# A change to a kernel

A Trainium2 kernel in raw Bass. Each change is traced through the code before it is run; then its result is given, and at the end why.

## The inputs

From the reference program:

~~~python
kernel_name = 'mk_gnn_preln_d2_gnn_r16_832a70'
~~~

The reference program's inputs, by name, type and shape:

~~~text
x: float32 [1250, 512]
src: int32 [21250]
dst: int32 [21250]
L0_gnn_W: float32 [512, 512]
L0_gnn_b_w: float32 [512]
L0_gnn_a: float32 [1024]
L0_gnn_b_a: float32 []
L1_gnn_gate_W: float32 [512, 4]
L1_gnn_gate_b: float32 [4]
L1_gnn_Wl: float32 [4, 2, 512, 512]
L1_gnn_bl: float32 [4, 2, 512]
L1_gnn_Wr: float32 [4, 2, 512, 512]
~~~

## The kernel

This version passes the check below. Parts that the changes do not touch are left out, as marked.

~~~python
from contextlib import ExitStack
import concourse.bass as bass
from concourse import mybir
F32 = mybir.dt.float32
F32R = mybir.dt.float32r
BF16 = mybir.dt.bfloat16
F16 = mybir.dt.float16
I32 = mybir.dt.int32
ALU = mybir.AluOpType
ACT = mybir.ActivationFunctionType
AX = mybir.AxisListType
class Signal:
    def __init__(self, sem, start=0):
        self.sem, self.start = sem, start
    def __call__(self, base, k=0, R=0):
        return self.sem, base + (self.start + k - R)
def gnn_kernel(nc, x, src, dst, W0, b_w, a_vec, b_a, gate_W, gate_b, Wl, bl, Wr, out):
    N, D = x.shape
    E = src.shape[0]
    NE = Wl.shape[0]
    P = 125
    T = N // P
    KC = D // 128
    NCH = E // P
    CR = 32
    CG = -(-NCH // CR)
    CU = 8
    NU = -(-NCH // CU)
# ... lines 29 to 36 left out
    NP = T // 2
    Q = 2 * P
# ... lines 39 to 41 left out
    S = 128
# ... lines 43 to 45 left out
    assert N == T * P and D == KC * 128 and E == NCH * P and NCH == NG * G
# ... lines 47 to 51 left out
    with ctx:
        base = ctx.enter_context(nc.sbuf_tensor("arena", [128, 212800], mybir.dt.uint8))
        origin = 16512
        def at(name, shape, dt, offset):
            return nc.alloc_sbuf_tensor_at(name, shape, dt, offset=origin + offset)
        R1, R2, R3, R4, R5 = 50016, 90976, 130976, 170976, 191456
# ... lines 58 to 68 left out
        ident = keep("ident", [128, 128], F32)
        ones = keep("ones", [128, 128], F32)
# ... lines 71 to 75 left out
        ba_c = keep("ba_c", [P, 1], F32)
# ... lines 77 to 94 left out
        nat_hi = at("nat_hi", [P, T, D], F32R, R1)
        nat_lo = at("nat_lo", [P, T, D], F32R, R1 + 20480)
        xs = at("xs", [P, T, D], F32, R4)
# ... lines 98 to 105 left out
        wbase_i = at("wbase_i", [P, NW], I32, 20672)
        q_i = at("q_i", [2 * CR + 1, P], I32, 20896)
        q_f = at("q_f", [2 * CR + 1, P], F32, 21408)
# ... lines 109 to 115 stand in the diff
        g_c2 = at("g_c2", [NW, NCH], F32, 30816)
        g_it = at("g_it", [NW, NCH], F32, 31520)
        g_it_i = at("g_it_i", [NW, NCH], I32, 32224)
# ... lines 119 to 128 left out
        W0_hi = at("W0_hi", [128, KC, D], F32R, o3)
        W0_lo = at("W0_lo", [128, KC, D], F32R, o3 + 8192)
        h_f = at("h_f", [P, D], F32, o3 + 16384)
# ... lines 132 to 135 left out
        W0_f = at("W0_f", [128, KC, D], F32, 34016)
        o4 = [R5]
        def early(name, shape, dt):
            size = 4 if dt != F16 else 2
            for n in shape[1:]:
                size *= n
            t = at(name, shape, dt, o4[0])
            o4[0] += (size + 31) // 32 * 32
            return t
        e_gc = early("e_gc", [P, CG * CR], F32)
        iota_h = early("iota_h", [P, WT], F16)
        wbase = early("wbase", [P, NW], F32)
# ... lines 148 to 162 stand in the diff
        diag = early("diag", [P, 8, P], F32)
        assert o4[0] <= R5 + 12032
        row_low = at("row_low", [P, N], F32, R2)
# ... lines 166 to 181 left out
        h2_f = at("h2_f", [P, T, D], F32, R3)
# ... lines 183 to 185 left out
        ag1 = at("ag1", [P, 4, D], F32, R4 + 8192)
# ... lines 187 to 192 left out
        raw = at("raw", [128, KC, D], F32, R4)
        he_t = at("he_t", [P, 4, D], F32, R4 + 8192)
        assert W1_at[1] + 16384 <= R2 and R4 + 16384 <= W1_at[0] and W1_at[0] + 16384 <= row_at
        b1_b = at("b1_b", [P, 2, D], F32, row_at)
# ... lines 197 to 230 left out
        hrow = [at(f"hrow_{k}", [S, D], F32, 162624 + 2048 * k) for k in range(4)]
        assert 162624 + 4 * 2048 <= R4
        b2_b = at("b2_b", [S, NE, D], F32, R4)
        tg = [at(f"tg_{k}", [S, D], F32, 179168 + 2048 * k) for k in range(3)]
        tm = at("tm", [S, D], F32, 185312)
        CTl = at("CTl", [P, T, S], F32R, 187360)
        heT_b, aggT_b = (at(n, [128, 2, KC, S], F32R, 192480 + 4096 * k) for k, n in enumerate(("heT", "aggT")))
        agn = at("agn", [S, D], F32, 200672)
# ... lines 239 to 244 left out
        t_d = nc.dram_tensor("t_d", [NE, P, T, D], F32).ap()
        rec_d = nc.dram_tensor("rec_d", [NT * S, 8], F32).ap()
        ps = ctx.enter_context(nc.psum_tensor("ps", [128, 8, 512], F32))
        def signals(names, start=0):
            return [Signal(ctx.enter_context(nc.semaphore(n)), start) for n in names.split()]
        pad_ready, edges_in, x_in, w0_in, vec_in, small_in, gw_in, ct_out, x2_out, rest_in = signals(
            "pad_ready edges_in x_in w0_in vec_in small_in gw_in ct_out x2_out rest_in")
# ... lines 252 to 272 left out
             "q_consts row_made sel_ready sel2_ready q_ready square_ready hot_made hot_ready rows_ready rows_turned cols_ready spans_ready "
             "spans_spread n_ready n_summed tab_f_ready tab_turned tab_ready")
        column_ready, step_ready, more_ready, batch_done, flag_ready = signals(
# ... lines 276 to 285 stand in the diff
         stats_ready) = signals(
            "low_ready zl_ready ze_ready pf_ready ph_ready pl_ready p_used summed den_done rden_ready x2_ready "
            "stats_ready")
# ... lines 289 to 323 left out
        def f32(ap):
            return ap.bitcast(F32)
# ... lines 326 to 329 left out
        QN = N // Q
# ... lines 331 to 352 left out
        def _(sp):
# ... lines 354 to 357 left out
            sp.dma_start(gb_b[:], gate_b.partition_broadcast(P)).then_inc(vec_in.sem, 16)
# ... lines 359 to 362 left out
            sp.wait_ge(*sd_spread(3))
            sp.dma_start(gw_f[:], gate_W.rearrange("(c k) e -> k c e", k=128)).then_inc(gw_in.sem, 16)
            with sp.Fori(0, QN) as q:
# ... lines 366 to 373 left out
            def load_b1(x):
                sp.dma_start(b1_b[:, x % 2, :], bl[LE[x], 0, :].partition_broadcast(P)).then_inc(b1_in.sem, 16)
# ... lines 376 to 389 left out
            for x in range(NE):
# ... lines 391 to 398 left out
                else:
                    for p, e in enumerate(PO):
                        sp.dma_start(b2_b[:, p, :], bl[e, 1, :].partition_broadcast(S)).then_inc(b2_in.sem, 16)
# ... lines 402 to 430 left out
        def _(pool):
            g = nc.gpsimd
            step = [0]
            def link(ins):
                step[0] += 1
                ins.then_inc(pool_step.sem, 1)
                pool.wait_ge(*pool_step(step[0]))
# ... lines 438 to 444 left out
            link(g.memset(ident[:], 0.0))
            g.affine_select(out=ident[:], in_=ident[:], compare_op=ALU.not_equal, fill=1.0, base=0,
                            pattern=[[-1, 128]], channel_multiplier=1).then_inc(consts.sem, 1)
            link(g.memset(ones[:], 1.0))
# ... lines 449 to 458 stand in the diff
            link(g.iota(g_it_i[:], pattern=[[1, NCH]], base=0, channel_multiplier=0))
            g.tensor_copy(g_it[:], g_it_i[:]).then_inc(consts.sem, 1)
# ... lines 461 to 467 left out
            g.memset(tab_b[:], 0).then_inc(consts.sem, 1)
            link(g.memset(spark[:], 0.0))
# ... lines 470 to 478 stand in the diff
                for k, n in enumerate(AGG_ORDER):
                    if k > 0:
# ... lines 481 to 483 left out
                    g.tensor_tensor(rest[:], f32(rest[:]), f32(CT_hi[:, :, n * P:(n + 1) * P]), ALU.subtract
                                    ).then_inc(rest_ready.sem, 1)
            pool.wait_ge(*c_out(64 * QN))
# ... lines 487 to 522 left out
            pool.wait_ge(*c_out(64 * QN))
# ... lines 524 to 549 left out
        def _(act):
            a = nc.scalar
            def copy(o, i):
                return a.activation(o, i, ACT.Copy)
            act.sem_inc(window_out.sem, window_out.start)
            edges_of(act, 1, dst)
            act.dma_start(W0_f[:], W0.rearrange("(c k) d -> k c d", k=128)).then_inc(w0_in.sem, 16)
# ... lines 557 to 587 left out
            def product_high(t):
                act.wait_ge(*hw_done(t + 1))
                copy(nat_hi[:, t, :], ps[0:P, 6, :]).then_inc(hw_hi_ready.sem, 1)
            def turned_high0(b):
# ... lines 592 to 594 left out
                copy(hT_hi[:], ps[:, 5, 0:KC * P].rearrange("p (c n) -> p c n", n=P)).then_inc(hT_hi_ready.sem, 1)
            def windows_out(b):
                act.wait_ge(*batch_done(b + 1))
                for k in range(BW):
                    copy(CT[:, :, (b * BW + k) * W:(b * BW + k + 1) * W], ps[0:P, k, 0:WT].rearrange(
                        "p (i t) -> p t i", t=T)).then_inc(window_out.sem, 1)
            for u in range(NU):
                hot_columns(u)
                if u == 3:
                    act.wait_ge(*rows_turned(1))
                    copy(e_gc[:], ps[0:P, 7, 0:CG * CR]).then_inc(cols_ready.sem, 1)
                if u == 9:
# ... lines 607 to 615 stand in the diff
                if u == 18:
                    act.wait_ge(*var_ready(1))
                    a.activation(std[:], std[:], ACT.Sqrt).then_inc(std_ready.sem, 1)
                    act.wait_ge(*norm_ready(1))
                    norm(0)
            for b in range(T):
                if b > 0:
                    product_high(b - 1)
# ... lines 624 to 629 left out
                windows_out(b)
            def row_out(k):
                act.wait_ge(*sd_spread(k + 1))
# ... lines 633 to 639 stand in the diff
                if g >= RA:
                    act.wait_ge(*pf_ready(g + 1 - RA))
                for m in range(2):
                    s = g % NP * 2 + m
                    last = a.activation(z_e[:, n, m, :], z_l[:, n, m, :], ACT.Exp, bias=s_low[:, s:s + 1])
                last.then_inc(ze_ready.sem, 1)
            def weights_high(g):
# ... lines 647 to 651 left out
                copy(p_hi[:, n], p_f[:, n]).then_inc(ph_ready.sem, 1)
            def counts_out(q, r):
# ... lines 654 to 657 left out
                a.activation(c_nat[:, r // 3, r % 3 * 4 * P:(r % 3 * 4 + n) * P], ps[0:P, 6 + r % 2, 0:n * P],
                             ACT.Copy, accum_out=deg_part[:, q * 6 + r:q * 6 + r + 1]).then_inc(c_nat_ready.sem, 1)
            for g in range(NP * QN + 3):
                if g < NP * QN:
# ... lines 662 to 667 stand in the diff
                    for r in range(6):
                        if NP * q + (r + 2) // 2 + 3 == g:
                            counts_out(q, r)
            act.wait_ge(*gw_in(16))
            copy(gw[:, :, 0:NE], gw_f[:]).then_inc(gw_hi_ready.sem, 1)
# ... lines 673 to 680 left out
            act.wait_ge(*c_out(64 * QN - 64))
            for t in range(2):
                norm2(t)
            act.wait_ge(*p_used(NP * QN))
            for t in range(T):
                act.wait_ge(*h2_ready(t + 1))
                copy(nat_hi[:, t, :], h2_f[:, t, :]).then_inc(h2_hi_ready.sem, 1)
# ... lines 688 to 692 left out
                copy(h2T_hi[:, :, t * P:(t + 1) * P], ps[:, 6 + t % 2, 0:KC * P].rearrange("p (c n) -> p c n", n=P)
# ... lines 694 to 704 left out
            def mean1_high(i):
                t = AGG_ORDER[i]
                act.wait_ge(*ag1_turned(i + 1))
                if i == 0:
                    act.wait_ge(*turned2(T))
                    act.wait_ge(*c_out(64 * QN))
                    act.wait_ge(*h2_lo_ready(T))
                copy(agT_hi[:, :, t * P:(t + 1) * P], ps[:, AGG_TURN[i], 0:KC * P].rearrange("p (c n) -> p c n", n=P)
# ... lines 713 to 718 left out
            def load_second(x):
                if x > 0:
                    act.wait_ge(*w2_out(16 * x))
                for k, w in enumerate((Wl, Wr)):
                    act.dma_start(f32(W2[:, k * KC:(k + 1) * KC, D:]), w[LE[x], 1].rearrange("(c k) d -> k c d", k=128)
                                  ).then_inc(w2_raw_in.sem, 16)
            def cut_high(x, k):
# ... lines 726 to 730 left out
                for c in range(KC):
                    if k < 2:
                        last = copy(W1[k][:, c, 0:D], raw[:, c, :])
                    else:
                        w = W2[:, (k - 2) * KC + c, :]
                        last = copy(w[:, 0:D], f32(w[:, D:]))
                    last.then_inc(w_hi_ready.sem, 1)
            def hidden(x, g):
                for t in GROUPS[g]:
# ... lines 740 to 742 left out
                    a.activation(HE[:, t, 0:D], he_t[:, (x * T + t) % 4, :], ACT.Relu).then_inc(he_hi_ready.sem, 1)
# ... lines 744 to 791 left out
            def mean_high(i):
                act.wait_ge(*agg_turned(i + 1))
                copy(aggT[0], ps[:, 5, :].rearrange("p (c n) -> p c n", n=S)
# ... lines 795 to 805 left out
        def _(dve):
            v = nc.vector
            step = [0]
            def link(ins):
                step[0] += 1
                ins.then_inc(dve_step.sem, 1)
                dve.wait_ge(*dve_step(step[0]))
# ... lines 813 to 815 left out
            v.tensor_scalar(q_row[0:CR, :], q_f[0:CR, :], 2.0, None, ALU.mult)
            v.memset(q_row[CR:2 * CR, :], -1.0)
            link(v.tensor_tensor(q_f[2 * CR:, :], q_f[2 * CR:, :], q_f[2 * CR:, :], ALU.mult))
            link(v.tensor_scalar(q_row[2 * CR:, :], q_f[2 * CR:, :], -1.0, 1.0, ALU.mult, ALU.add))
            dve.sem_inc(row_made.sem, 1)
            dve.wait_ge(*q_consts(2))
            for k in range(2):
                c = slice(8 * k, 8 * k + 8)
                v.tensor_tensor(q_sel[:, c, :], q_row[:].unsqueeze(1).broadcast_to([2 * CR + 1, 8, P]),
                                q_at[:, c].unsqueeze(2).broadcast_to([2 * CR + 1, 8, P]), ALU.mult
# ... lines 826 to 828 left out
            link(v.tensor_scalar(e_t[:], e_i[:, 0], 1.0 / P, -0.496, ALU.mult, ALU.add))
            link(v.tensor_scalar(e_t[:], e_t[:], MAGIC, MAGIC, ALU.add, ALU.subtract))
            v.scalar_tensor_tensor(e_q[0:CR, :, :], e_t[:], float(-P), e_src[:], ALU.mult, ALU.add).then_inc(q_ready.sem, 1)
# ... lines 832 to 834 left out
            dve.wait_ge(*consts(CONSTS))
            v.tensor_tensor(e_dg[:], ident[0:CR, 0:CR].unsqueeze(1).broadcast_to([CR, 2 * CG, CR]),
                            e_mm[:].rearrange("p a g -> p (a g)").unsqueeze(2).broadcast_to([CR, 2 * CG, CR]),
# ... lines 838 to 843 stand in the diff
            v.scalar_tensor_tensor(g_c1[:], g_hit[:], -1000.0, g_it[:], ALU.mult, ALU.add)
            link(v.scalar_tensor_tensor(g_c2[:], g_it[:], 1.0, g_hit[:], ALU.add, ALU.mult))
            v.tensor_reduce(tab_f[:, 0:1], g_c1[:], AX.X, ALU.min)
            link(v.tensor_reduce(hi1[:], g_c2[:], AX.X, ALU.max))
            link(v.tensor_scalar(tab_f[:, 0:1], tab_f[:, 0:1], 1000.0, None, ALU.add))
            link(v.tensor_tensor(cnt[:], hi1[:], tab_f[:, 0:1], ALU.subtract))
            link(v.tensor_scalar(cnt[:], cnt[:], 1.0, float(1 / G), ALU.max, ALU.mult))
            link(v.tensor_scalar(g_b[:, 0:NG], g_it[:, 0:NG], cnt[:], -0.05, ALU.subtract, ALU.is_lt))
            link(v.tensor_reduce(tab_f[:, 1:2], g_b[:, 0:NG], AX.X, ALU.add))
            link(v.tensor_scalar(top[:], tab_f[:, 1:2], float(-G), float(NCH), ALU.mult, ALU.add))
# ... lines 854 to 859 left out
            link(v.tensor_scalar(fl_f[:, 1:2], fl_f[:, 0:1], 1.0, float(G * P), ALU.add, ALU.mult))
# ... lines 861 to 863 left out
            v.tensor_copy(tab_b[0:1, :, 0:BW], ps[0:1, 7, 4:4 + NW].rearrange("o (b k) -> o b k", k=BW))
            link(v.tensor_reduce(tab_m[:], ps[0:1, 7, 4 + NW:4 + 2 * NW].rearrange("o (b k) -> o b k", k=BW),
                                 AX.X, ALU.max))
# ... lines 867 to 875 stand in the diff
            link(last)
            for t in range(T):
                last = v.bn_aggr(x_mv[:, t, :], x_stats[:, t, :])
            link(last)
            v.tensor_scalar(std[:], x_mv[:, :, 1], EPS, None, ALU.add).then_inc(var_ready.sem, 1)
# ... lines 881 to 893 stand in the diff
            dve.wait_ge(*vec_in(16))
            def one_hots(slot, w, first):
                for k in range(G):
                    last = v.tensor_scalar(onehot_g[:, slot, k, :], iota_h[:], wbase[:, bass.ds(w, 1)],
                                           e_gc[:, bass.ds(first + k, 1)], ALU.subtract, ALU.is_equal)
                return last
            def product_low(t):
                dve.wait_ge(*hw_hi_ready(t + 1))
                v.tensor_tensor(nat_lo[:, t, :], ps[0:P, 6, :], f32(nat_hi[:, t, :]), ALU.subtract).then_inc(hw_lo_ready.sem, 1)
            def turned_low0(b):
                dve.wait_ge(*hT_hi_ready(b + 1))
                v.tensor_tensor(hT_lo[:], ps[:, 5, 0:KC * P].rearrange("p (c n) -> p c n", n=P), f32(hT_hi[:]),
                                ALU.subtract).then_inc(hT_lo_ready.sem, 1)
            def tile_and_batch(b):
# ... lines 908 to 920 left out
                if b > 0:
                    product_low(b - 1)
# ... lines 923 to 938 left out
            def spread_out(k):
                t, n = 4 * k, SPREAD[k]
                to = t % 8
                v.tensor_tensor(diag[:, to:to + n, :], ident[0:P, 0:P].unsqueeze(1).broadcast_to([P, n, P]),
                                s_both[:, t:t + n, 0].unsqueeze(2).broadcast_to([P, n, P]), ALU.mult
                                ).then_inc(sd_ready.sem, 1)
            dve.wait_ge(*flag_ready(1))
            for b in range(T):
                tile_and_batch(b)
                if b == T - 1:
                    spread_out(0)
                    spread_out(1)
            dve.wait_ge(*batch_done(T))
            source_sums(T - 2, 2)
            v.tensor_scalar(s_low[:], s_both[:, :, 1], s_add[:], SLOPE, ALU.add, ALU.mult).then_inc(low_ready.sem, 1)
            v.tensor_scalar(s_rest[:], s_both[:, :, 1], s_add[:], 1.0 - SLOPE, ALU.add, ALU.mult).then_inc(low_ready.sem, 1)
            def scaled_row(q):
                dve.wait_ge(*row_ready(q // 2 + 1))
                n = slice(q * Q, (q + 1) * Q)
                v.tensor_scalar(row_low[:, n], row[0:P, n], SLOPE, None, ALU.mult).then_inc(low_ready.sem, 1)
            def attended(q):
# ... lines 960 to 965 left out
                for i in range(2):
                    v.scalar_tensor_tensor(xs[:, q * 2 + i, :], ps[0:P, q % 2 * 2 + i, :], rden[:, i:i + 1],
                                           xs[:, q * 2 + i, :], ALU.mult, ALU.add).then_inc(x2_ready.sem, 1)
# ... lines 969 to 971 left out
            def columns(g):
                return slice(g // NP * Q, (g // NP + 1) * Q)
            def arguments(g):
# ... lines 975 to 977 left out
                for m in range(2):
                    s = g % NP * 2 + m
# ... lines 980 to 982 left out
            def sums_of(g):
                return g // NP * (NP - 1) + max(g % NP, 1)
            def weights(g):
                n, s = g % RA, g % NP * 2
                if g % NP == 0:
                    dve.wait_ge(*window_out((g // NP + 1) * 2 * BW))
                dve.wait_ge(*ze_ready(g + 1))
                if g >= RA:
                    dve.wait_ge(*pl_ready(g + 1 - RA))
                    dve.wait_ge(*summed(sums_of(g - RA)))
                v.scalar_tensor_tensor(p_f[:, n], z_e[:, n], P_MAX, CT[:, s:s + 2, columns(g)], ALU.min, ALU.mult
                                       ).then_inc(pf_ready.sem, 1)
            def sum_up(g):
                q, j, n = g // NP, g % NP, g % RA
# ... lines 997 to 1004 left out
            def weights_low(g):
# ... lines 1006 to 1009 left out
                v.tensor_tensor(p_lo[:, n], p_f[:, n], f32(p_hi[:, n]), ALU.subtract).then_inc(pl_ready.sem, 1)
            scaled_row(0)
            dve.wait_ge(*low_ready(3))
            for g in range(NP * QN + 2):
                if g < NP * QN:
# ... lines 1015 to 1024 stand in the diff
                    scaled_row(g // NP + 1)
# ... lines 1026 to 1031 stand in the diff
                for t in range(n.start, n.stop):
                    last = v.bn_aggr(x_mv[:, t, :], x_stats[:, t, :])
                link(last)
                v.tensor_scalar(std[:, n], x_mv[:, n, 1], EPS, None, ALU.add).then_inc(var2_ready.sem, 1)
            def scaled(k, n):
                dve.wait_ge(*std2_ready(k + 1))
                link(v.reciprocal(rstd[:, n], std[:, n]))
                v.scalar_tensor_tensor(shift[:, n], x_mv[:, n, 0], -1.0, rstd[:, n], ALU.mult, ALU.mult
                                       ).then_inc(norm2_ready.sem, 1)
            early, late = slice(0, T - 2), slice(T - 2, T)
            dve.wait_ge(*stats_ready(T - 2))
            normed(0, early)
            with dve.If(counts_beyond(dve)):
                dve.wait_ge(*ct_out(16))
            dve.wait_ge(*c_turned(6 * QN))
            def counts_high(t):
                v.tensor_copy(CT_hi[:, t, :], CT[:, t, :]).then_inc(ct_hi_ready.sem, 1)
            dve.wait_ge(*pf_ready(NP * QN))
            counts_high(0)
            scaled(0, early)
            attended(QN - 1)
# ... lines 1053 to 1055 left out
            v.tensor_tensor(gw[:, :, NE:], gw_f[:], f32(gw[:, :, 0:NE]), ALU.subtract).then_inc(gw_lo_ready.sem, 1)
            counts_high(1)
            dve.wait_ge(*c_nat_ready(6 * QN))
# ... lines 1059 to 1061 left out
            for t in range(T):
                dve.wait_ge(*h2_hi_ready(t + 1))
                v.tensor_tensor(nat_lo[:, t, :], h2_f[:, t, :], f32(nat_hi[:, t, :]), ALU.subtract
# ... lines 1065 to 1070 left out
                v.tensor_tensor(h2T_lo[:, :, t * P:(t + 1) * P], ps[:, 6 + t % 2, 0:KC * P].rearrange(
                    "p (c n) -> p c n", n=P), f32(h2T_hi[:, :, t * P:(t + 1) * P]), ALU.subtract
# ... lines 1073 to 1075 left out
            link(v.tensor_tensor(lg_s[:], both[:, :, 0], gb_b[:].unsqueeze(1).broadcast_to([P, T, NE]), ALU.add))
            link(v.tensor_tensor(lg[:], lg_s[:], both[:, :, 1], ALU.add))
            dve.sem_inc(logits_out.sem, 1)
            def over_experts(ap):
                return ap.unsqueeze(2).broadcast_to([P, T, NE])
            link(v.tensor_reduce(lg_m[:], lg[:], AX.X, ALU.max))
            v.tensor_tensor(lg_s[:], lg[:], over_experts(lg_m[:]), ALU.subtract).then_inc(lg_s_ready.sem, 1)
            def mean1_low(i):
                t = AGG_ORDER[i]
                dve.wait_ge(*agT_hi_ready(i + 1))
                v.tensor_tensor(agT_lo[:, :, t * P:(t + 1) * P], ps[:, AGG_TURN[i], 0:KC * P].rearrange(
                    "p (c n) -> p c n", n=P), f32(agT_hi[:, :, t * P:(t + 1) * P]), ALU.subtract
# ... lines 1088 to 1090 left out
            def cut_low(x, k):
                for c in range(KC):
                    w = W1[k][:, c, :] if k < 2 else W2[:, (k - 2) * KC + c, :]
                    whole = raw[:, c, :] if k < 2 else f32(w[:, D:])
                    dve.wait_ge(*w_hi_ready(KC * cut_number(x, k) + c + 1))
                    v.tensor_tensor(w[:, D:], whole, f32(w[:, 0:D]), ALU.subtract).then_inc(w_lo_ready.sem, 1)
# ... lines 1097 to 1100 left out
            link(v.tensor_tensor(lg[:], lg_e[:], over_experts(lg_r[:]), ALU.mult))
# ... lines 1102 to 1104 left out
            for e in range(NE):
                for f in range(e + 1, NE):
                    link(v.tensor_tensor(cmp[:], lg[:, :, e], lg[:, :, f], ALU.is_ge))
                    v.tensor_tensor(rank[:, :, e], rank[:, :, e], cmp[:], ALU.subtract)
                    link(v.tensor_tensor(rank[:, :, f], rank[:, :, f], cmp[:], ALU.add))
            link(v.scalar_tensor_tensor(gates[:], rank[:], 1.5, lg[:], ALU.is_lt, ALU.mult))
# ... lines 1111 to 1115 left out
            def hidden(x, g):
# ... lines 1117 to 1124 left out
                def low(t):
                    n = x * T + t
                    dve.wait_ge(*he_hi_ready(n + 1))
                    v.scalar_tensor_tensor(HE[:, t, D:], he_t[:, n % 4, :], 0.0, f32(HE[:, t, 0:D]), ALU.max,
                                           ALU.subtract).then_inc(he_lo_ready.sem, 1)
# ... lines 1130 to 1138 left out
            def places():
# ... lines 1140 to 1153 left out
                link(v.tensor_tensor(base_e[:], end_e[:], nt_e[:], ALU.subtract))
                link(v.tensor_scalar(base_e[:], base_e[:], float(S), None, ALU.mult))
                link(v.tensor_tensor(place[:], place[:], before, ALU.add))
                link(v.tensor_tensor(place[:], place[:], base_e[:].unsqueeze(1).broadcast_to([P, T, NE]), ALU.add))
            def tables():
# ... lines 1159 to 1163 left out
                link(v.tensor_scalar(tile_h[:], tile_e[:], 2.0, -2.0, ALU.is_ge, ALU.mult))
                v.tensor_tensor(tab_t[:, 0:NT, 0], tile_e[:], tile_h[:], ALU.add)
                v.tensor_scalar(tab_t[:, 0:NT, 1], tile_e[:], 32.0 * T, 1.0, ALU.mult, ALU.add)
                v.tensor_scalar(tab_t[:, 0:NT, 2], tile_e[:], 32.0 * KC, 1.0, ALU.mult, ALU.add)
                link(v.tensor_copy(tab_t[:, 0:NT, 4], tile_e[:]))
                link(v.tensor_scalar(tile_h[:], tile_f[0:1, 0:NT], end_e[0:1, PO[0]:PO[0] + 1],
                                     nt_e[0:1, PO[0]:PO[0] + 1], ALU.is_ge, ALU.mult))
                for e in PO[1:-1]:
                    link(v.tensor_scalar(tile_e[:], tile_f[0:1, 0:NT], end_e[0:1, e:e + 1], nt_e[0:1, e:e + 1],
                                         ALU.is_ge, ALU.mult))
                    link(v.tensor_tensor(tile_h[:], tile_h[:], tile_e[:], ALU.add))
                v.tensor_scalar(tab_t[:, 0:NT, 3], tile_h[:], 16.0, 16.0, ALU.mult, ALU.max)
                v.tensor_scalar(tab_t[:, NT, 0:2], end_e[0:1, PO[0]:PO[0] + 2], 1.0, None, ALU.add).then_inc(table_ready.sem, 1)
            def records():
# ... lines 1178 to 1180 left out
                for k in range(2):
                    link(v.scalar_tensor_tensor(picked[:], nth[:], float(k + 1), mask[:], ALU.is_equal, ALU.mult))
                    v.tensor_tensor(prod[0][:], picked[:], place[:], ALU.mult)
                    v.tensor_tensor(prod[1][:], picked[:], gates[:], ALU.mult)
                    link(v.tensor_tensor(prod[2][:], picked[:], first_e[:].unsqueeze(1).broadcast_to([P, T, NE]),
                                         ALU.mult))
# ... lines 1187 to 1199 left out
            def counts_in(i):
# ... lines 1201 to 1206 left out
                with dve.If(beyond):
# ... lines 1208 to 1210 left out
                    for r, n in enumerate(TURNS):
                        v.tensor_tensor(CTl[:, 4 * r:4 * r + n, :], ps[0:P, r, 0:n * S].rearrange(
                            "p (c n) -> p c n", n=S), f32(CTs[:, 4 * r:4 * r + n, :]), ALU.subtract
# ... lines 1214 to 1230 left out
            def turned_low(i):
                dve.wait_ge(*heT_hi_ready(i + 1))
                v.scalar_tensor_tensor(heT[1], ps[:, 3, :].rearrange("p (c n) -> p c n", n=S), 0.0,
                                       f32(heT[0]), ALU.max, ALU.subtract).then_inc(heT_lo_ready.sem, 1)
            def mean_low(i):
                dve.wait_ge(*aggT_hi_ready(i + 1))
                v.tensor_tensor(aggT[1], ps[:, 5, :].rearrange("p (c n) -> p c n", n=S), f32(aggT[0]),
                                ALU.subtract).then_inc(aggT_lo_ready.sem, 1)
# ... lines 1239 to 1259 left out
        def _(pe):
            mm = nc.tensor.matmul
            for s in (step_used, more_used, tiles_done):
                pe.sem_inc(s.sem, s.start)
            def three(o, l_hi, l_lo, r_hi, r_lo, start, stop):
                mm(o, l_hi, r_hi, start=start, stop=False)
                mm(o, l_hi, r_lo, start=False, stop=False)
                return mm(o, l_lo, r_hi, start=False, stop=stop)
            def hot_block(u):
# ... lines 1269 to 1278 left out
                for h in range(2):
                    n = min(CU // 2, NCH - u * CU - h * CU // 2)
                    if n > 0:
                        c = slice(m + h * CU // 2, m + h * CU // 2 + n)
# ... lines 1283 to 1301 stand in the diff
                mm(ps[0:NW, 6, 0:2 * CG * CR], ones[0:CR, 0:NW], e_dg[:].rearrange("p a c -> p (a c)"), start=True,
                   stop=True).then_inc(spans_spread.sem, 1)
            def turn_edges():
                pe.wait_ge(*rows_ready(1))
                for g in range(CG):
                    last = nc.tensor.transpose(ps[0:P, 7, g * CR:(g + 1) * CR], e_g[:, g, :], ident[0:CR, 0:CR])
                last.then_inc(rows_turned.sem, 1)
            def sum_tables():
                pe.wait_ge(*n_ready(1))
                pe.wait_ge(*cols_ready(1))
                mm(ps[0:NW, 7, 0:1], tri[:], tab_f[:, 1:2], start=True, stop=True).then_inc(n_summed.sem, 1)
                pe.wait_ge(*tab_f_ready(1))
                for k in range(3):
                    last = mm(ps[0:1, 7, 4 + k * NW:4 + (k + 1) * NW], tab_f[:, k:k + 1], ident[0:NW, 0:NW], start=True,
                              stop=True)
                last.then_inc(tab_turned.sem, 1)
            for u in range(NU):
                hot_block(u)
                if u == 2:
                    spread_spans()
                if u == 3:
# ... lines 1323 to 1342 stand in the diff
                              onehot_g[:, slot, j, :], start=opens and j == 0, stop=j == G - 1,
                              skip_group_check=True)
                return last
            def spread(k):
                pe.wait_ge(*sd_ready(k + 1))
                n, to = SPREAD[k], 4 * k % 8
                mm(ps[0:P, SPREAD_BANKS[k], 0:n * P], ones[0:P, 0:P], diag[:, to:to + n, :].rearrange("p a c -> p (a c)"),
                   start=True, stop=True).then_inc(sd_spread.sem, 1)
            def tile_and_batch(b):
# ... lines 1352 to 1355 left out
                else:
                    pe.wait_ge(*wa_ready(2))
                    pe.wait_ge(*tab_ready(1))
                pe.wait_ge(*h_ready(b + 1))
                for c in range(KC):
                    last = nc.tensor.transpose(ps[:, 5, c * P:(c + 1) * P], h_f[:, c * 128:(c + 1) * 128],
                                               ident[0:P, 0:P])
# ... lines 1363 to 1377 left out
                for c in range(KC):
                    first = mm(o, hT_hi[:, c], wa[:, c], start=c == 0, stop=False, skip_group_check=True)
                    if c == 0:
                        first.then_inc(batch_done.sem, 1)
                    last = mm(o, hT_lo[:, c], wa[:, c], start=False, stop=c == KC - 1, skip_group_check=True)
# ... lines 1383 to 1388 left out
                mm(o, ones_2[:], bw_2[:], start=True, stop=False)
                for c in range(KC):
                    mm(o, hT_hi[:, c], W0_hi[:, c], start=False, stop=False)
                    mm(o, hT_hi[:, c], W0_lo[:, c], start=False, stop=False)
                    last = mm(o, hT_lo[:, c], W0_hi[:, c], start=False, stop=c == KC - 1)
                last.then_inc(hw_done.sem, 1)
            pe.wait_ge(*hot_ready(NU))
            pe.wait_ge(*w0_lo_ready(1))
            pe.wait_ge(*bw_lo_ready(1))
# ... lines 1398 to 1401 left out
            def weight_sums(q):
                pe.wait_ge(*summed((q + 1) * (NP - 1)))
                for i in range(2):
                    for m in range(2):
                        last = mm(ps[0:P, 4 + q % 2, 2 * i:2 * i + 2], p_sums[q % 2][:, m, i * P:(i + 1) * P], ones[0:P, 0:2],
                                  start=m == 0, stop=m == 1, skip_group_check=True)
                last.then_inc(den_done.sem, 1)
            def turn_counts(q, r):
# ... lines 1410 to 1413 left out
                for k in range(n):
                    t = r % 3 * 4 + k
                    last = nc.tensor.transpose(ps[0:P, 6 + r % 2, k * P:(k + 1) * P],
                                               CT[:, t, q * Q + r // 3 * P:q * Q + r // 3 * P + P], ident[0:P, 0:P])
                last.then_inc(c_turned.sem, 1)
            def weighted_sums(q):
                for j in range(NP):
                    g = q * NP + j
# ... lines 1422 to 1437 left out
            for q in range(QN):
# ... lines 1439 to 1446 left out
            weight_sums(QN - 1)
            def turn2(t):
                pe.wait_ge(*h2_ready(t + 1))
                if t < 2:
                    pe.wait_ge(*c_nat_ready(6 * QN))
                else:
                    pe.wait_ge(*h2T_lo_ready(t - 1))
                for c in range(KC):
                    last = nc.tensor.transpose(ps[:, 6 + t % 2, c * P:(c + 1) * P], h2_f[:, t, c * 128:(c + 1) * 128],
                                               ident[0:P, 0:P])
                last.then_inc(turned2.sem, 1)
            def logits(t):
# ... lines 1459 to 1461 left out
                for c in range(KC):
                    mm(o, h2T_hi[:, c, n], gw[:, c], start=c == 0, stop=False, skip_group_check=True)
                    last = mm(o, h2T_lo[:, c, n], gw[:, c], start=False, stop=c == KC - 1, skip_group_check=True)
                last.then_inc(logits_done.sem, 1)
            def neighbours1(t, k):
                if t == T - 1:
                    with pe.If(beyond):
                        for n in AGG[k]:
                            pe.wait_ge(*rest_ready(AGG_ORDER.index(n) + 1))
                            for u in range(T):
                                mm(ps[0:P, AGG_BANK[n], :], rest[:, u, :], nat_hi[:, u, :], start=False, stop=False)
                                last = mm(ps[0:P, AGG_BANK[n], :], rest[:, u, :], nat_lo[:, u, :], start=False,
                                          stop=False)
                            last.then_inc(rest_used.sem, 1)
                for n in (6, 7, 8, 9, 5) if k == 1 and t == 0 else AGG[k]:
# ... lines 1477 to 1483 left out
                    mm(o, count, nat_hi[:, t, :], start=t == 0, stop=False)
                    last = mm(o, count, nat_lo[:, t, :], start=False, stop=t == T - 1)
                    if t == T - 1:
                        last.then_inc(ag_done.sem, 1)
            def turn_means1(i):
# ... lines 1489 to 1491 left out
                for c in range(KC):
                    last = nc.tensor.transpose(ps[:, AGG_TURN[i], c * P:(c + 1) * P], ag1[:, i % 4, c * 128:(c + 1) * 128],
                                               ident[0:P, 0:P])
# ... lines 1495 to 1499 left out
            for t in range(T):
                pe.wait_ge(*h2_lo_ready(t + 1))
                pe.wait_ge(*ct_hi_ready(t + 1))
                if t == 0:
                    pe.wait_ge(*x2_ready(2 * QN))
# ... lines 1505 to 1542 left out
            for x in range(NE):
                for g, tiles in enumerate(GROUPS):
# ... lines 1545 to 1555 left out
                    if x == 0 and g == 0:
# ... lines 1557 to 1559 left out
                        mm(ps[0:P, 7, 64:64 + T * NE], ones[0:P, 0:P], marks, start=True, stop=True,
                           skip_group_check=True).then_inc(route_done.sem, 1)
# ... lines 1562 to 1659 left out
~~~

## The check

Each version is built for the chip and then run in the instruction-level simulator with its race detector on. The run must end, and the outputs must be finite and agree with the reference within bounds. A version can fail by a data race, a semaphore race, a deadlock, NaN or inf, wrong values, a read of memory that it has not written, or a refusal by the build. The simulator fills memory that was never written with NaN and refuses most reads of bytes that still belong to an earlier tile. The race detector takes semaphore waits and drains, with what follows from them, as order. Queue order serves between TensorE's matmuls and transposes, except in the row-tile case below; on another engine it does not order a compute instruction's write after an earlier compute instruction's read, whatever the distance. It also counts as data races, when nothing orders them, two engines on one PSUM bank and 32-partition quadrant, reads included; two matmuls from different row tiles of one tiling mode into one bank and quadrant; and two Pool instructions in which different Q7 cores both read or both write the same 16 partitions, the cores being counted from each operand's start partition. A wait on an engine's compute instruction covers its earlier compute instructions. Most reads of SBUF or PSUM bytes last written under another tensor's name are refused, padding included.

## Change 1, to the kernel above

~~~diff
--- before.py
+++ after.py
@@ -109,7 +109,9 @@
         q_row = at("q_row", [2 * CR + 1, P], F32, 21920)
         q_at = at("q_at", [2 * CR + 1, CR], F32, 22432)
         q_sel = at("q_sel", [2 * CR + 1, CR, P], F32R, R1 + 20480)
-        W0_t = at("W0_t", [128, KC, D], F32, R1)
+        a_b = at("a_b", [128, 2, D], F32, R1)
+        bw_b = at("bw_b", [P, D], F32, R1 + 4096)
+        spill = [at(f"spill_{k}", [128, D], F32, R1 + 6144 + 2048 * k) for k in range(2)]
         g_b = at("g_b", [NW, NCH], F32, 28704)
         g_hit = at("g_hit", [NW, NCH], F32, 29408)
         g_c1 = at("g_c1", [NW, NCH], F32, 30112)
@@ -148,15 +150,13 @@
         tab_x = early("tab_x", [1, NW, 4], I32)
         tab_b = early("tab_b", [1, T, 8], I32)
         fl_f = early("fl_f", [1, 2], F32)
-        a_c = early("a_c", [128, 2, KC], F32)
-        bw_c = early("bw_c", [128, KC], F32)
-        ab_c = early("ab_c", [128, KC], F32)
+        wa_f = early("wa_f", [128, KC, 2], F32)
+        ab = early("ab", [P, 2], F32)
         wa = early("wa", [128, KC, 4], F32R)
         s_add = early("s_add", [P, 1], F32)
         s_part = early("s_part", [P, T, 2], F32)
         s_both = early("s_both", [P, T, 2], F32)
         spark = early("spark", [1, 1], F32)
-        bw_f = early("bw_f", [1, D], F32)
         bw_2 = early("bw_2", [33, D], F32R)
         ones_2 = early("ones_2", [33, P], F32R)
         column = early("column", [P, 2 * BW, G], F32)
@@ -276,10 +276,10 @@
             "column_ready step_ready more_ready batch_done flag_ready")
         (more_used,) = signals("more_used", 1)
         step_used, window_out = signals("step_used window_out", BW)
-        (w0_hi_ready, w0_lo_ready, w0_turned, w0t_ready, wa_done, wa_ready, ab_ready, ab_summed,
+        (w0_hi_ready, w0_lo_ready, wa_f_ready, ab_ready, wa_ready,
          var_ready, std_ready, norm_ready, h_ready, turned, hT_hi_ready, hT_lo_ready, s_done, hw_done,
          hw_hi_ready, hw_lo_ready, bw_hi_ready, bw_lo_ready, sums_used, small_ready, s_ready, sd_ready, sd_spread, row_ready) = signals(
-             "w0_hi_ready w0_lo_ready w0_turned w0t_ready wa_done wa_ready ab_ready ab_summed "
+             "w0_hi_ready w0_lo_ready wa_f_ready ab_ready wa_ready "
              "var_ready std_ready norm_ready h_ready turned hT_hi_ready hT_lo_ready s_done hw_done "
              "hw_hi_ready hw_lo_ready bw_hi_ready bw_lo_ready sums_used small_ready s_ready sd_ready sd_spread row_ready")
         (low_ready, zl_ready, ze_ready, pf_ready, ph_ready, pl_ready, p_used, summed, den_done, rden_ready, x2_ready,
@@ -449,10 +449,9 @@
             pool.sem_inc(consts.sem, 1)
             link(g.memset(f32(e_q[2 * CR:, :, :]), 1.0))
             pool.sem_inc(q_consts.sem, 1)
-            pool.dma_start(a_c[:], a_vec.rearrange("(w k j) -> k w j", w=2, j=KC)).then_inc(small_in.sem, 16)
-            pool.dma_start(bw_c[:], b_w.rearrange("(k j) -> k j", j=KC)).then_inc(small_in.sem, 16)
+            pool.dma_start(a_b[:].rearrange("p w d -> p (w d)"), a_vec.partition_broadcast(128)).then_inc(small_in.sem, 16)
+            pool.dma_start(bw_b[:], b_w.partition_broadcast(P)).then_inc(small_in.sem, 16)
             pool.dma_start(ba_c[:], b_a.partition_broadcast(P)).then_inc(small_in.sem, 16)
-            pool.dma_start(bw_f[:], b_w.unsqueeze(0)).then_inc(small_in.sem, 16)
             link(g.memset(tri[:], 1.0))
             g.affine_select(out=tri[:], in_=tri[:], compare_op=ALU.is_gt, fill=0.0, base=0,
                             pattern=[[1, NW]], channel_multiplier=-1).then_inc(consts.sem, 1)
@@ -470,9 +469,6 @@
             link(g.memset(f32(bw_2[:]), 0.0))
             link(g.memset(f32(ones_2[:]), 1.0))
             pool.sem_inc(small_ready.sem, 1)
-            pool.wait_ge(*small_in(64))
-            link(g.tensor_tensor(ab_c[:], a_c[:, 0, :], a_c[:, 1, :], ALU.add))
-            g.tensor_tensor(ab_c[:], ab_c[:], bw_c[:], ALU.mult).then_inc(ab_ready.sem, 1)
             with pool.If(counts_beyond(pool)):
                 pool.wait_ge(*ct_out(16))
                 pool.wait_ge(*ct_hi_ready(T))
@@ -607,9 +603,9 @@
                     act.wait_ge(*w0_in(16))
                     copy(W0_hi[:], W0_f[:]).then_inc(w0_hi_ready.sem, 1)
                 if u == 10:
-                    act.wait_ge(*small_in(64))
+                    act.wait_ge(*small_in(48))
                     act.wait_ge(*small_ready(1))
-                    copy(bw_2[0:1, :], bw_f[:]).then_inc(bw_hi_ready.sem, 1)
+                    copy(bw_2[0:1, :], bw_b[0:1, :]).then_inc(bw_hi_ready.sem, 1)
                 if u == 12:
                     act.wait_ge(*tab_ready(1))
                     columns(0)
@@ -633,7 +629,6 @@
                 t, n = 4 * k, SPREAD[k]
                 copy(row[0:P, t * P:(t + n) * P], ps[0:P, SPREAD_BANKS[k], 0:n * P]).then_inc(row_ready.sem, 1)
             row_out(0)
-            product_high(T - 1)
             def exponentials(g):
                 n = g % RA
                 act.wait_ge(*zl_ready(g + 1))
@@ -662,6 +657,8 @@
                     exponentials(g)
                 if 1 <= g <= NP * QN:
                     weights_high(g - 1)
+                if g == 1:
+                    product_high(T - 1)
                 if g in (2, 8):
                     row_out({2: 1, 8: 2}[g])
                 for q in range(QN):
@@ -838,6 +835,15 @@
                             ALU.mult).then_inc(spans_ready.sem, 1)
             link(v.scalar_tensor_tensor(e_g[:], e_g[:], float(T), e_t[:], ALU.mult, ALU.add))
             dve.sem_inc(rows_ready.sem, 1)
+            def source_vectors(w):
+                for c in range(KC):
+                    if w * KC + c >= 2:
+                        dve.wait_ge(*wa_f_ready(w * KC + c - 1))
+                    v.scalar_tensor_tensor(spill[c % 2][:], W0_f[:, c, :], 1.0, a_b[:, w, :], ALU.mult, ALU.mult,
+                                           accum_out=wa_f[:, c, w:w + 1]).then_inc(wa_f_ready.sem, 1)
+            dve.wait_ge(*w0_in(16))
+            dve.wait_ge(*small_in(48))
+            source_vectors(0)
             dve.wait_ge(*spans_spread(1))
             link(v.tensor_scalar(g_b[:], ps[0:NW, 6, CG * CR:CG * CR + NCH], w_lo[:], float(W - 1), ALU.subtract, ALU.is_le))
             link(v.scalar_tensor_tensor(g_hit[:], ps[0:NW, 6, 0:NCH], w_lo[:], g_b[:], ALU.is_ge, ALU.mult))
@@ -867,9 +873,11 @@
             v.tensor_copy(tab_b[0:1, :, BW + 1], ps[0:1, 7, 4 + 2 * NW:4 + 3 * NW].rearrange(
                 "o (b k) -> o b k", k=BW)[:, :, 0])
             v.tensor_scalar(tab_b[0:1, :, BW], tab_m[:], 1.0, None, ALU.min).then_inc(tab_ready.sem, 1)
-            for j in range(KC):
-                dve.wait_ge(*w0_turned(j + 1))
-                v.tensor_copy(W0_t[:, j, :], ps[:, 4 + j % 2, :]).then_inc(w0t_ready.sem, 1)
+            source_vectors(1)
+            for w in range(2):
+                dve.wait_ge(*wa_f_ready(2 * KC - 1 + w))
+                v.scalar_tensor_tensor(spill[w][0:P, :], bw_b[:], 1.0, a_b[0:P, w, :], ALU.mult, ALU.mult,
+                                       accum_out=ab[:, w:w + 1]).then_inc(ab_ready.sem, 1)
             dve.wait_ge(*x_in(32))
             for t in range(T):
                 last = v.bn_stats(x_stats[:, t, :], xs[:, t, :])
@@ -881,13 +889,12 @@
             dve.wait_ge(*w0_hi_ready(1))
             v.tensor_tensor(W0_lo[:], W0_f[:], f32(W0_hi[:]), ALU.subtract).then_inc(w0_lo_ready.sem, 1)
             dve.wait_ge(*bw_hi_ready(1))
-            v.tensor_tensor(bw_2[32:33, :], bw_f[:], f32(bw_2[0:1, :]), ALU.subtract).then_inc(bw_lo_ready.sem, 1)
-            dve.wait_ge(*wa_done(1))
-            both_a = ps[:, 6, 0:2 * KC].rearrange("p (c w) -> p c w", w=2)
-            link(v.tensor_copy(wa[:, :, 0:2], both_a))
-            v.tensor_tensor(wa[:, :, 2:4], both_a, f32(wa[:, :, 0:2]), ALU.subtract).then_inc(wa_ready.sem, 1)
-            dve.wait_ge(*ab_summed(1))
-            v.tensor_tensor(s_add[:], ps[0:P, 4, 0:1], ba_c[:], ALU.add).then_inc(wa_ready.sem, 1)
+            v.tensor_tensor(bw_2[32:33, :], bw_b[0:1, :], f32(bw_2[0:1, :]), ALU.subtract).then_inc(bw_lo_ready.sem, 1)
+            dve.wait_ge(*wa_f_ready(2 * KC))
+            link(v.tensor_copy(wa[:, :, 0:2], wa_f[:]))
+            v.tensor_tensor(wa[:, :, 2:4], wa_f[:], f32(wa[:, :, 0:2]), ALU.subtract).then_inc(wa_ready.sem, 1)
+            dve.wait_ge(*ab_ready(2))
+            v.tensor_scalar(s_add[:], ab[:, 0:1], ab[:, 1:2], ba_c[:], ALU.add, ALU.add).then_inc(wa_ready.sem, 1)
             dve.wait_ge(*std_ready(1))
             link(v.reciprocal(rstd[:], std[:]))
             v.scalar_tensor_tensor(shift[:], x_mv[:, :, 0], -1.0, rstd[:], ALU.mult, ALU.mult).then_inc(norm_ready.sem, 1)
@@ -1015,10 +1022,6 @@
                     if g > 0 and g % NP == 0:
                         dve.wait_ge(*low_ready(3 + g // NP))
                     arguments(g)
-                if g == 1:
-                    product_low(T - 1)
-                    dve.wait_ge(*sd_spread(1))
-                    spread_out(2)
                 if 1 <= g <= NP * QN:
                     weights(g - 1)
                 if g % NP == 4 and g // NP + 1 < QN:
@@ -1026,6 +1029,10 @@
                 if g >= 2:
                     sum_up(g - 2)
                     weights_low(g - 2)
+                if g == 2:
+                    product_low(T - 1)
+                    dve.wait_ge(*sd_spread(1))
+                    spread_out(2)
                 if g > NP and g % NP == 3:
                     attended(g // NP - 1)
             def normed(k, n):
@@ -1283,19 +1290,6 @@
                         last = mm(ps[0:P, u % 2 * 2 + h, 0:n * P], e_q[:, g, :], q_sel[:, c, :].rearrange("p c n -> p (c n)"),
                                   start=True, stop=True)
                 last.then_inc(hot_made.sem, 1)
-            def wa_part(c):
-                for j in range(KC):
-                    last = mm(ps[:, 6, 2 * c:2 * c + 2], W0_t[:, j, c * 128:(c + 1) * 128], a_c[:, :, j], start=j == 0,
-                              stop=j == KC - 1, skip_group_check=True)
-                if c == KC - 1:
-                    last.then_inc(wa_done.sem, 1)
-            def turn_w0(j):
-                if j > 1:
-                    pe.wait_ge(*w0t_ready(j - 1))
-                for c in range(KC):
-                    last = nc.tensor.transpose(ps[:, 4 + j % 2, c * 128:(c + 1) * 128],
-                                               W0_f[:, c, :].rearrange("p (k j) -> p j k", j=KC)[:, j, :], ident[:])
-                last.then_inc(w0_turned.sem, 1)
             def spread_spans():
                 pe.wait_ge(*consts(2))
                 pe.wait_ge(*spans_ready(1))
@@ -1323,20 +1317,6 @@
                     turn_edges()
                 if u == 6:
                     sum_tables()
-                if 8 <= u < 8 + KC:
-                    if u == 8:
-                        pe.wait_ge(*w0_in(16))
-                    turn_w0(u - 8)
-                if u == 16:
-                    pe.wait_ge(*small_in(64))
-                    pe.wait_ge(*w0t_ready(KC))
-                if 16 <= u < 16 + KC:
-                    wa_part(u - 16)
-                if u == NU - 2:
-                    pe.wait_ge(*ab_ready(1))
-                    for c in range(KC):
-                        last = mm(ps[0:P, 4, 0:1], ones[:, 0:P], ab_c[:, c:c + 1], start=c == 0, stop=c == KC - 1)
-                    last.then_inc(ab_summed.sem, 1)
             def count_step(k, slot, first, opens):
                 for j in range(G):
                     last = mm(ps[0:P, k, 0:WT], onehot_p[:, bass.ds(first + j, 1), :].rearrange("p o n -> p (o n)"),
~~~

### Trace

1. Hunks in order.
- Names at R1: `W0_t` goes. `a_b` is at R1 (4096 B), `bw_b` at R1+4096 (2048 B), and `spill_0/1` at R1+6144 and R1+8192.
- Early area: `a_c`, `bw_c`, `ab_c` and `bw_f` go; `wa_f` and `ab` arrive.
- Signals: `w0_turned`, `w0t_ready`, `wa_done` and `ab_summed` go; `wa_f_ready` arrives, and `ab_ready` moves from Pool to Vector.
- Pool: three small DMAs instead of four, and the two `ab_c` operations go.
- Scalar: waits on `small_in(48)`, copies `bw_b[0:1]`, and `product_high(T-1)` moves to g == 1.
- Vector: `source_vectors` and the two bias dots are added; `wa` and `s_add` come from SBUF; `product_low(T-1)` and `spread_out(2)` move to the end part of g == 2.
- Tensor: `turn_w0`, `wa_part` and the `ab` matmuls go (banks 4, 5, 6).

2. Sizes. `nat_hi` takes 20480 B as [P, T, D], and `W0_hi` takes 8192 B as [128, KC, D]. So D = 512, KC = 4, T = 10 and NP = 5. The new R1 names end at R1+10240, before `q_sel` at R1+20480. `W0_f` is 34016 to 42208, below R1 = 50016. The early area loses more than 2048 B and gains 64 B, so its assertion still holds. Whether another early tensor stands in R1..R1+10240 would be in left-out lines; no printed name does, other than `nat_hi`.

3. DMA operands. `a_b[:].rearrange("p w d -> p (w d)")` is [128, 1024], and `a_vec` holds 2·512 values broadcast over 128 partitions. `b_w` is one-dimensional, because the old code used `b_w.unsqueeze(0)`, so `bw_b` is [P, 512]. Three DMAs with 16 each give `small_in` 48. All printed waits, on Scalar and Vector, ask for 48, the total, so no partial sum of several DMAs is taken as completion.

4. Can the early Vector waits deadlock? Vector now waits on `w0_in(16)` and `small_in(48)` before `spans_spread(1)`. The W0 DMA is issued by Scalar right after `edges_of(act, 1, dst)`. The Pool DMAs come just after its last `q_consts` increment. Neither waits for anything after this point on Vector. Closed.

5. Values. `W0_f[k, c, d]` is W0[128c+k, d], so each accumulator gives wa_f[k, c, w] = Σ_d W0·a[w, d]. The old transposes formed the same sum with d = 4k'+j. The two biases give ab0 + ab1 = Σ b_w(a0+a1), and `s_add` adds `ba_c`. Both pointer scalars there are F32, and the Trainium skill (VectorE) asks that two pointer scalars share a dtype. The multiplier 1.0 changes nothing. How `accum_out` is reduced is the builder's matter; the code plainly takes it as a sum.

6. Do `spill` writes race? Let n = 4w+c. For n = 0 and 1 there is no wait, and the slots are 0 and 1. For n = 2 the wait is `wa_f_ready(1)`, so n = 0 has ended, the previous user of slot 0. For n = 4 (w = 1, c = 0) it is 3, so n = 2 has ended. For n = 7 it is 6, so n = 5 has ended. The first bias dot waits for 7, so n = 6 is done with slot 0. The second waits for 8, so n = 7 is done with slot 1. Each accumulator column is distinct. `spill` is never read.

7. Read-after-write on Vector. `wa_f_ready(2 * KC)` = 8 precedes `tensor_copy(wa[:, :, 0:2], wa_f[:])`, whose `link` precedes the subtraction. `ab_ready(2)` precedes `s_add`. Vector has itself waited on `small_in(48)`, which also covers `ba_c`. The bias row's low part starts both SBUF inputs at partition 0 and writes partition 32 as before, after `bw_hi_ready(1)`.

8. Can `nat_hi` overwrite `a_b`, `bw_b` or `spill` too soon? `product_high(0)` waits for `hw_done(1)`. Tensor reaches that only after `wa_ready(2)`, `w0_lo_ready(1)` and `bw_lo_ready(1)`. The second `wa_ready` increment is on `s_add`, after every dot. `bw_lo_ready` follows Vector's low-part read, and through `bw_hi_ready` the Scalar read of `bw_b`. All three names are dead by then.

9. Removed Tensor waits. Bank 6 held the spans that Vector reads after `spans_spread(1)`. The next Tensor write there is the product of tile 0, behind `wa_ready(2)`, which Vector raises after those reads. Bank 5's first tile transpose has the same gate. The removed waits on `w0_in` and `small_in` served operands Tensor no longer reads: `W0_hi` and `W0_lo` arrive through `w0_lo_ready`. Bank 7's table reads end at `tab_ready(1)`, also waited on. The first `wa` read is behind `wa_ready(2)`.

10. Pool without the `small_in(64)` wait and the `ab_c` pair: `link` counts in Python, so `pool_step` stays consistent. `small_ready` is raised after the linked memsets. The code below it waits on its own signals. A left-out wait for `small_in(64)` would hang, but none is printed.

11. The moved last product. Scalar at g = 0 does `exponentials(0)`. At g = 1 it does `exponentials(1)`, `weights_high(0)` and `product_high(9)`. At g = 2 it reaches `row_out(1)`. Vector at g = 1 does `arguments(1)` and `weights(0)`. At g = 2 it does `arguments(2)`, `weights(1)`, `sum_up(0)` and `weights_low(0)`, then `product_low(9)`, needing `hw_hi_ready(10)` from Scalar's g = 1. Scalar's `weights_high(0)` needs `pf_ready(1)` from Vector's g = 1. No cycle there. `row_out(2)` is at Scalar g = 8 and needs `sd_ready(3)` from Vector g = 2; `scaled_row(2)` at g = 9 asks only for `row_ready(2)`.

12. Does bank 6 get overwritten before `product_low(9)`? `sd_ready(3)` still follows `product_low`, so anything after `spread(2)` on Tensor stays ordered. But `pl_ready(1)` no longer implies the product is finished, while `pl_ready(2)` at g = 3 still does. `turn_counts(q, r)` writes bank 6 for even r, and its waits are left out. Scalar takes r = 0 out only at g = 4. Tile 9 of `nat_lo` is needed only at j = 4 of the first group, whose `pl_ready(5)` comes later still. No printed line makes a race. `diag[:, 0:n]` is rewritten only after `sd_spread(1)`.

13. Forecast. Riskiest new access is the placement of `a_b`, `bw_b` and `spill` inside `nat_hi`, closed by `pe.wait_ge(*wa_ready(2))` before the product that `hw_done(1)` announces. Next is bank 6 after the moved product, whose deciding waits are not printed. The printed lines give ordered dots, matching counts and equal arithmetic, so a pass is expected.

Verdict before the run: it passes the check (chance of passing: 83 in 100).

### Result

The version passed the check. It also gave the right result on a Trainium2 chip.

## Why change 1 passed

A near version failed with a data race:

~~~text
RaceCondition: Single-core race (core 0)
WRITE(spill_0_93) without proper synchronization with prior op WRITE(spill_0_93) which is DVE instruction #18, but this WRITE is only synchronized with DVE instructions through #17.
[cut]
~~~

From that version to this one:

~~~diff
--- before.py
+++ after.py
@@ -838,4 +838,6 @@
             def source_vectors(w):
                 for c in range(KC):
+                    if w * KC + c >= 2:
+                        dve.wait_ge(*wa_f_ready(w * KC + c - 1))
                     v.scalar_tensor_tensor(spill[c % 2][:], W0_f[:, c, :], 1.0, a_b[:, w, :], ALU.mult, ALU.mult,
                                            accum_out=wa_f[:, c, w:w + 1]).then_inc(wa_f_ready.sem, 1)
@@ -874,4 +876,5 @@
             source_vectors(1)
             for w in range(2):
+                dve.wait_ge(*wa_f_ready(2 * KC - 1 + w))
                 v.scalar_tensor_tensor(spill[w][0:P, :], bw_b[:], 1.0, a_b[0:P, w, :], ALU.mult, ALU.mult,
                                        accum_out=ab[:, w:w + 1]).then_inc(ab_ready.sem, 1)
@@ -1020,4 +1023,6 @@
                         dve.wait_ge(*low_ready(3 + g // NP))
                     arguments(g)
+                if 1 <= g <= NP * QN:
+                    weights(g - 1)
                 if g % NP == 4 and g // NP + 1 < QN:
                     scaled_row(g // NP + 1)
~~~

The easiest break is the scratch output of the new dots. Eight dots in `source_vectors` and two bias dots write `spill[0]` and `spill[1]` alternately. Nothing reads them, yet each reuse is a second write of the same bytes by Vector.

With n = w·4 + c, `if w * KC + c >= 2:` waits for `wa_f_ready(n - 1)`, so dot n − 2, the slot's last writer, has ended. The bias dots wait for 7 and 8, covering dots 6 and 7.

The near version lacks these waits. It also lacks the `weights(g - 1)` call in the later Vector loop, which does not touch `spill` and is not what the message reports. Its message names two writes of `spill_0_93`, the earlier being DVE instruction #18, with order only through #17. The pair is likely dots 0 and 2. The message decides the rule: on Vector, queue order does not order a write after an earlier write for the detector.

The other new risks close as well. `nat_hi` covers `a_b`, `bw_b` and `spill`, but `product_high(0)` needs `hw_done(1)`, which lies behind `wa_ready(2)`, raised in full only after all ten dots. `bw_lo_ready(1)` covers the later reads of `bw_b`.

The trace in hindsight. The forecast was right. Step 6 decided it: it ran the slots by hand and found the previous writer covered at dots 2, 4 and 7 and at both bias dots. Step 8 closed the overlay with `nat_hi`. Step 13 ranked that overlay as riskiest; the near run broke at the spill reuse instead, which step 6 had closed. Step 12 left open `turn_counts`, whose waits are not printed; step 2 left open other early names at R1, step 5 the accumulator's reduction, and step 10 a left-out wait for 64. Step 11 took the wait in `weights_high` from left-out lines. The pass settles these for the check.

To carry over. When Vector dots are added only for their `accum_out`, treat the discarded main output as a real write: for each reuse of a scratch slot, count that a semaphore wait covers the dot that last wrote it.
